# A change to a kernel

A Trainium2 kernel in raw Bass. Each change is traced through the code before it is run; then its result is given, and at the end why.

## The inputs

From the reference program:

~~~python
kernel_name = 'mk_decoder_preln_d1_seqx_r8_6795c0'
~~~

The reference program's inputs, by name, type and shape:

~~~text
x: float32 [128, 64, 128]
ctx_1024: float32 [128, 64, 128]
mask_BxS2_if1: int32 [128, 64]
L0_attn_Wq: float32 [128, 128]
L0_attn_Wk: float32 [128, 128]
L0_attn_Wv: float32 [128, 128]
L0_attn_Wo: float32 [128, 128]
L0_ffn_ln_scale: float32 [128]
L0_ffn_ln_bias: float32 [128]
L0_ffn_gate_w: float32 [8, 128]
L0_ffn_Wg: float32 [8, 128, 256]
L0_ffn_Wu: float32 [8, 128, 256]
L0_ffn_Wd: float32 [8, 256, 128]
L0_ffn_sWg: float32 [128, 256]
L0_ffn_sWu: float32 [128, 256]
L0_ffn_sWd: float32 [256, 128]
~~~

## The kernel

This version passes the check below. Parts that the changes do not touch are left out, as marked.

~~~python
import numpy as np
import concourse.bass as bass
from concourse import mybir
from contextlib import ExitStack
F32 = mybir.dt.float32
BF16 = mybir.dt.bfloat16
F32R = mybir.dt.float32r
I32 = mybir.dt.int32
ALU = mybir.AluOpType
ACT = mybir.ActivationFunctionType
AX = mybir.AxisListType.X
P = 128
SEQS, T, D = 128, 64, 128
TOKENS = SEQS * T
H, DH = 16, 8
HALF = DH // 2
TILES = TOKENS // P
GT = 4
GROUPS = TILES // GT
GS = GT * P // T
GN = GT * P
R, C = 8, 2
NP = GS // 2
RH = R // 2
PN = 2 * R * T
E9 = DH + 1
SHARED_FROM = GROUPS + 2
BEHIND = 4
RING = 4
E, INTER, TOP = 8, 256, 2
CH = INTER // P
LN_EPS, DEN_EPS, TOP_EPS = 1e-5, 1e-6, 1e-5
SCALE = DH ** -0.5
MASKED = -1e9 / SCALE
NEVER = -3e38
REGION = TOKENS + P
TILE_MAX = (TOP * TOKENS + E * (P - 1)) // P
SPARE = TILE_MAX - TOP * TOKENS // P
ROW = D + 2
NOWHERE = 1 << 20
UNROLL = 15
TURNS = TILE_MAX // UNROLL
LAG = 6
E_RING = 6
TILE_BITS = 7
C_STEPS = 21
X_FIRST = 4 * GT
B_LOADS = 4
SET_ZERO, SET_DVE = 9, 8
Y_RING = 4
SB_ALIGN = 32
CONST = {"ident": P, "late": T, "cos": HALF, "turn": C * HALF, "row": RH, "quarter": C, "half": C, "order": E, "before": P,
         "region": E, "place": GT * TOP, "upto": E * E, "tile": TILE_MAX}
CONST_AT = dict(zip(CONST, np.cumsum([0, *CONST.values()])[:-1].tolist()))
CONST_N = sum(CONST.values())
def shape_constants():
    c = np.zeros((P, CONST_N), np.float32)
    def part(name):
        return c[:, CONST_AT[name]:CONST_AT[name] + CONST[name]]
    p = np.arange(P)
    part("ident")[:] = np.eye(P)
    part("late")[:] = np.where((p % T)[:, None] < np.arange(T)[None, :], NEVER, 0.0)
    inv = np.float32(10000.0) ** (-np.arange(HALF, dtype=np.float32) / np.float32(HALF))
    ang = (p % T).astype(np.float32)[:, None] * inv[None, :].astype(np.float32)
    part("cos")[:] = np.cos(ang)
    part("turn")[:] = np.concatenate([-np.sin(ang), np.sin(ang)], axis=1)
    part("row")[:] = (p // DH % RH)[:, None] == np.arange(RH)[None, :]
    part("quarter")[:] = (p // (DH * RH) % C)[:, None] == np.arange(C)[None, :]
    part("half")[:] = (p // T)[:, None] == np.arange(C)[None, :]
    part("order")[:] = np.arange(E, 0, -1)[None, :]
    part("before")[:] = p[:, None] < p[None, :]
    part("region")[:] = np.arange(E)[None, :] * REGION
    n = np.arange(GT * TOP)
    part("place")[:] = p[:, None] + (n // TOP * P + n % TOP * TOKENS)[None, :]
    part("upto")[:] = np.tril(np.ones((E, E))).reshape(1, -1)
    part("tile")[:] = np.arange(TILE_MAX)[None, :]
    return c
def on(g):
    return not isinstance(g, int) or 0 <= g < GROUPS
def since(g, first):
    return not isinstance(g, int) or g >= first
def decoder_block(nc, x, ctx, mask, wq, wk, wv, wo, ln_scale, ln_bias, gate_w, wg, wu, wd, swg, swu, swd,
                  consts, out):
    routed = nc.dram_tensor("routed", [E * REGION + SPARE * P, ROW], F32, kind="Internal").ap()
    mixed = nc.dram_tensor("mixed", [TOP * TOKENS, D], F32, kind="Internal").ap()
    with ExitStack() as stack:
        def sb(name, shape, dt=F32):
            room_of[name] = -(-nc.sbuf_base // SB_ALIGN) * SB_ALIGN
            return stack.enter_context(nc.sbuf_tensor(name, shape, dt))
        def in_room_of(other, name, shape, dt):
            return nc.alloc_sbuf_tensor_at(name, shape, dt, offset=room_of[other])
        room_of = {}
        pair_x = stack.enter_context(nc.psum_tensor("pair_x", [P, PN], F32))
        pair_y = stack.enter_context(nc.psum_tensor("pair_y", [P, PN], F32))
        banks = [pair[:, n * 512:(n + 1) * 512] for pair in (pair_x, pair_y) for n in range(2)]\
            + [stack.enter_context(nc.psum_tensor(f"bank{n}", [P, 512], F32)) for n in range(4, 8)]
        A_O, B_O, FRONT0, FRONT1 = 4, 5, 6, 7
        S_UP, S_O = ((0, 1), (2, 3)), (4, 5)
        F_UP, F_HT, F_X, F_O = (0, 1, 2), (3, 4), 6, (5, 7)
        X = sb("X", [P, TILES, D])
        xfT = sb("xfT", [P, TOKENS])
        con = sb("con", [P, CONST_N])
        wqkvT = sb("wqkvT", [P, 3 * D])
        woT = sb("woT", [P, D])
        gateT = sb("gateT", [P, E])
        gate_sum = sb("gate_sum", [P, E])
        lnp = sb("lnp", [P, 2])
        shared_up_w = sb("shared_up_w", [P, 2, INTER])
        shared_down_w = sb("shared_down_w", [P, CH, D])
        shares = sb("shares", [P, P], BF16)
        before = sb("before", [P, P], BF16)
# ... lines 112 to 132 left out
        Vblk = sb("Vblk", [P, 2, GS, R, C, E9])
        Qblk = sb("Qblk", [P, RING, 2, RH, T])
        Am = sb("Am", [P, 2, 2, 2, RH, T])
# ... lines 136 to 149 left out
        Kblk = sb("Kblk", [P, RING, 2, RH, T])
        Cblk = sb("Cblk", [P, 2, GS, 2, C, RH // 2, 2, E9])
        mx = sb("mx", [P, 2, 2 * R])
        Ex = sb("Ex", [P, 2, 2, 2, RH, T])
        ExT = sb("ExT", [P, 2, 2, R // 2, C, T])
# ... lines 155 to 160 left out
        c_row = sb("c_row", [P, 2, GT, TOP, ROW])
# ... lines 162 to 164 left out
        c_pick = sb("c_pick", [P, TOP, GT, E])
        c_sel = sb("c_sel", [P, GT, E], BF16)
        c_m = sb("c_m", [P, GT])
        c_best = sb("c_best", [P, TOP, GT])
        c_pos = sb("c_pos", [P, GT, E])
        c_hit = sb("c_hit", [P, TOP, GT, E])
        c_at = sb("c_at", [P, GT, TOP])
        c_idx = sb("c_idx", [P, 2, GT, TOP], I32)
        c_place = sb("c_place", [P, GT, TOP])
# ... lines 174 to 195 left out
        f_x = in_room_of("ExT", "f_x", [P, UNROLL, ROW], F32)
# ... lines 197 to 202 left out
        f_sg, f_h, f_hT = (room[:, n * 3 * INTER:(n + 1) * 3 * INTER].rearrange("p (m i) -> p m i", i=INTER)
                           for room, n in ((qk[:, :], 0), (rot[:, :], 0), (Am[:].rearrange("p m i s r n -> p (m i s r n)"), 0)))
        f_y = in_room_of("Ex", "f_y", [P, UNROLL, D], F32)
# ... lines 206 to 228 left out
        mixed_v = mixed.rearrange("(o t p) d -> o p t d", o=TOP, p=P)
# ... lines 230 to 254 left out
        def _(sp):
# ... lines 256 to 295 left out
            for e in range(E):
                at = sp.value_load(t_pad[0:1, e:e + 1], min_val=e * REGION, max_val=e * REGION + TOKENS)
                sp.dma_start(routed[bass.ds(at, P), :], pad[:, :]).then_inc(S["t_padded"], 16)
# ... lines 299 to 301 left out
            for m in range(2):
                sp.wait_ge(c_sc[m], 16 * GT * TOP * (GROUPS // 2))
            def load_tile(t, u):
                at = sp.value_load(t_row[0:1, bass.ds(t * UNROLL + u, 1)], min_val=0,
# ... lines 306 to 308 left out
                sp.dma_start(f_x[:, u, :], routed[bass.ds(at, P), :]).then_inc(f_in[u], 16)
# ... lines 310 to 326 left out
        def _(pe):
# ... lines 328 to 340 left out
                elif since(f, 1):
                    pe.wait_ge(S["a_ph"], 2 * f)
                for t in range(GT):
                    ins = pe.transpose(banks[FRONT0][:, t * P:(t + 1) * P], a_xn[:, t, :], ident)
                ins.then_inc(S["a_xnT_ps"], 1)
            def a_project(f, h):
                if on(h):
                    pe.wait_ge(S["b_cTd"], h + 1)
                elif f >= 1:
                    pe.wait_ge(S["a_ph"], 2 * f)
                pe.wait_ge(S["a_xnTd"], f + 1)
                for m, bank in enumerate((FRONT1, FRONT0)):
                    for t in range(2):
                        n = 2 * m + t
                        ins = pe.matmul(banks[bank][:, t * 2 * D:(t + 1) * 2 * D], a_xnT[:, n * P:(n + 1) * P],
                                        wqkvT[:, 0:2 * D], start=True, stop=True)
                    ins.then_inc(S["a_qk_ps"], 1)
            def a_project_v(f):
                pe.wait_ge(S["a_qkd"], 2 * f + 1)
                for b in range(GS):
                    for c in range(C):
                        ins = pe.matmul(banks[FRONT1][c * T:(c + 1) * T, b * T:(b + 1) * T],
                                        a_xnT[:, b * T:(b + 1) * T],
                                        wqkvT[:, 2 * D:3 * D].rearrange("p (i c x) -> p c i x", i=2, c=C)[:, c],
                                        start=True, stop=True)
                ins.then_inc(S["a_v_ps"], 1)
            def turned_T(bank, a):
                v = rot[:, :].rearrange("p (t a d) -> p t a d", t=GT, a=2)
                w = phi[:, :].rearrange("p (t a d) -> p t a d", t=GT, a=2)
                for t in range(GT):
                    out_t = banks[bank][:, t * P:(t + 1) * P]
                    pe.matmul(out_t, v[:, t, a, :], ident, start=True, stop=False, is_transpose=True)
                    ins = pe.matmul(out_t, w[:, t, a, :], ident, start=False, stop=True, is_transpose=True)
                return ins
            def a_q_T(f, h, c):
                pe.wait_ge(S["a_r1"], f + 1)
                pe.wait_ge(S["a_r2"], 2 * f + 2)
                if on(c):
                    pe.wait_ge(S["c_xfTd"], c + 1)
                elif on(h):
                    pe.wait_ge(S["a_x1"], h + 1)
                else:
                    pe.wait_ge(S["a_vd"], C * f + C)
                turned_T(FRONT1, 0).then_inc(S["a_qT_ps"], 1)
            def a_k_T(f, h, d):
                if on(d):
                    pe.wait_ge(S["c_read"], d + 1)
                elif on(h):
                    pe.wait_ge(S["a_yTd"], h + 1)
                turned_T(FRONT0, 1).then_inc(S["a_kT_ps"], 1)
            def a_scores(a, j, par):
                pe.wait_ge(S["a_qb"], NP * a + j + 1)
                if j == 0:
                    pe.wait_ge(S["a_kcd"], C * a + C)
                if since(a, 2) and not (isinstance(a, int) and NP * (a - 2) + j < 2):
                    pe.wait_ge(S["b_eTd"], NP * (a - 2) + j - 1)
                elif not (isinstance(a, int) and a == 0 and j == 0):
                    pe.wait_ge(S["a_am"], NP * a + j)
                for i in range(2):
                    half = slice(i * T, (i + 1) * T)
                    pe.matmul(banks[i][:, :].rearrange("p (r n) -> p r n", n=T), never[half].rearrange("p c n -> p (c n)"),
                              query[half, :].rearrange("p (o n) -> p o n", o=1).to_broadcast([T, 2 * RH, T]),
                              start=True, stop=False)
                for s in range(2):
                    for i in range(2):
                        half = slice(i * T, (i + 1) * T)
                        ins = pe.matmul(banks[i][:, s * RH * T:(s + 1) * RH * T],
                                        Kc[half, par, 2 * j + s, :, :].rearrange("p c n -> p (c n)"),
                                        Qblk[half, j, s, :, :], start=False, stop=(s == 1))
                ins.then_inc(S["a_s"], 1)
            def a_values(a, j, par):
                pe.wait_ge(S["a_am"], NP * a + j + 1)
                if j == NP // 2:
                    pe.wait_ge(S["a_yd"], 2 * a + 1)
                elif j == 0:
                    if not since(a, 1):
                        pe.wait_ge(S["set_cp"], 3)
                    pe.wait_ge(S["a_vd"], C * a + C)
                    if since(a, 1):
                        pe.wait_ge(S["a_yd"], 2 * a)
                num = banks[A_O][:, j % 2 * H * E9:(j % 2 + 1) * H * E9]\
                    .rearrange("p (i c r e) -> p i c r e", i=2, c=C, e=E9)
                for r in range(R):
                    for s in range(2):
                        ins = pe.matmul(num[s * T:(s + 1) * T, r // RH, :, r % RH, :], Am[:, j % 2, r // RH, s, r % RH, :],
                                        Vblk[:, par, 2 * j + s, r, :, :], start=True, stop=True)
                ins.then_inc(S["a_av"], 1)
            def a_out_T(h, f, d):
                pe.wait_ge(S["a_yd"], 2 * h + 2)
                if on(f):
                    pe.wait_ge(S["a_qkd"], 2 * f + 2)
                elif on(d):
                    pe.wait_ge(S["c_ch"], C_STEPS * d + 1)
                for t in range(GT):
                    ins = pe.transpose(banks[FRONT0][:, t * P:(t + 1) * P], a_y[:, t, :], ident)
                ins.then_inc(S["a_yT_ps"], 1)
            def a_out(h, f):
                if on(f):
                    pe.wait_ge(S["a_vd"], C * f + C)
                else:
                    pe.wait_ge(S["b_cTd"], h + 1)
                pe.wait_ge(S["a_yTd"], h + 1)
                for t in range(GT):
                    ins = pe.matmul(banks[FRONT1][:, t * D:(t + 1) * D], a_yT[:, t * P:(t + 1) * P], woT[:, :],
                                    start=True, stop=True)
                ins.then_inc(S["a_o"], 1)
            def b_ctx_T(h, a):
                pe.wait_ge(S["b_in"], B_LOADS * 16 * (h + 1))
                if not isinstance(h, int) or h >= 1:
                    pe.wait_ge(S["b_qcd"], C * h)
                else:
                    pe.wait_ge(S["a_ph"], 2 * a + 1)
                for b in range(GS // 2):
                    ins = pe.transpose(banks[FRONT1][:, b * P:(b + 1) * P], ctxP[:, b, :], ident)
                ins.then_inc(S["b_cT_ps"], 1)
            def b_norm_T(h, f):
                pe.wait_ge(S["b_xnd"], GT * h + GT)
                if on(f):
                    pe.wait_ge(S["a_ph"], 2 * f + 1)
                for t in range(GT):
                    ins = pe.transpose(banks[FRONT1][:, t * P:(t + 1) * P], b_xn[:, t, :], ident)
                ins.then_inc(S["b_qT_ps"], 1)
            def b_scores(b, j, par):
                pe.wait_ge(S["b_kb"], NP * b + j + 1)
                if j == 0:
                    pe.wait_ge(S["b_qcd"], C * b + C)
                    pe.wait_ge(S["b_bi"], b + 1)
                if not (isinstance(b, int) and b == 0 and j == 0):
                    pe.wait_ge(S["b_sb"], NP * b + j)
                for i in range(2):
                    half = slice(i * T, (i + 1) * T)
                    keys = bias[half, par, 2 * j * T:2 * (j + 1) * T].rearrange("p (s r n) -> p s r n", s=2, r=1)\
                        .to_broadcast([T, 2, RH, T])
                    pe.matmul(banks[2 + i][:, :].rearrange("p (s r n) -> p s r n", s=2, r=RH), shares[half, :], keys,
                              start=True, stop=False)
                for s in range(2):
                    k = 2 * j + s
                    for i in range(2):
                        half = slice(i * T, (i + 1) * T)
                        ins = pe.matmul(banks[2 + i][:, s * RH * T:(s + 1) * RH * T],
                                        Qc[half, par, k, :, :].rearrange("p c n -> p (c n)"), Kblk[half, j, s, :, :],
                                        start=False, stop=(s == 1))
                ins.then_inc(S["b_s"], 1)
            def b_probs_T(b, j, a, a_j):
                pe.wait_ge(S["b_e"], NP * b + j + 1)
                if on(a):
                    pe.wait_ge(S["a_am"], NP * a + a_j + 1)
                else:
                    pe.wait_ge(S["b_eTd"], NP * b + j)
                for s in range(2):
                    for rp in range(R // 2):
                        ins = pe.transpose(banks[s][:, rp * P:(rp + 1) * P],
                                           Ex[:, j % 2, rp // 2, s, rp % 2 * 2:rp % 2 * 2 + 2, :]
                                           .rearrange("p r n -> p (r n)"), ident)
                ins.then_inc(S["b_eT_ps"], 1)
            def b_values(b, j, par):
                pe.wait_ge(S["b_eTd"], NP * b + j + 1)
                if j == NP // 2:
                    pe.wait_ge(S["b_yd"], 2 * b + 1)
                elif j == 0:
                    pe.wait_ge(S["b_cb"], 4 * b + 4)
                    if since(b, 1):
                        pe.wait_ge(S["b_yd"], 2 * b)
                for n in range(R):
                    i, c, r = n // RH, n // 2 % C, n % 2
                    at = j % 2 * H * E9 + n * 2 * E9
                    for s in range(2):
                        ins = pe.matmul(banks[B_O][s * T:(s + 1) * T, at:at + 2 * E9], ExT[:, j % 2, s, 2 * i + r, c, :],
                                        Cblk[:, par, 2 * j + s, i, c, r, :, :].rearrange("p q e -> p (q e)"),
                                        start=True, stop=True)
                ins.then_inc(S["b_av"], 1)
            def c_norm_T(c, h, par):
                pe.wait_ge(S["c_xf"], GT * c + GT)
                if on(h):
                    pe.wait_ge(S["a_x1"], h + 1)
                for t in range(GT):
                    ins = pe.transpose(banks[FRONT1][:, t * P:(t + 1) * P], c_row[:, par, t, 0, 0:D], ident)
                ins.then_inc(S["c_xfT_ps"], 1)
            def c_logits(c, f, d):
                if on(f):
                    pe.wait_ge(S["a_ph"], 2 * f + 2)
                elif on(d):
                    pe.wait_ge(S["c_read"], d + 1)
                pe.wait_ge(S["c_xfTd"], c + 1)
                for t in range(GT):
                    ins = pe.matmul(banks[FRONT0][:, t * E:(t + 1) * E], c_xfT[:, t * P:(t + 1) * P], gateT[:, :],
                                    start=True, stop=True)
                ins.then_inc(S["c_lg_ps"], 1)
            def c_positions(d, h):
                pe.wait_ge(S["c_seld"], d + 1)
                if on(h):
                    pe.wait_ge(S["a_yTd"], h + 1)
                bank = banks[FRONT0]
                pe.matmul(bank[:, 0:GT * E], before[:, :], c_sel[:, :, :].rearrange("p t e -> p (t e)"),
                          start=True, stop=False, skip_group_check=True)
                for t in range(GT - 1):
                    later = GT - 1 - t
                    pe.matmul(bank[:, (t + 1) * E:GT * E], ones[:, :],
                              c_sel[:, t:t + 1, :].to_broadcast([P, later, E]), start=False, stop=False,
                              skip_group_check=True)
                for t in range(GT):
                    ins = pe.matmul(bank[:, GT * E:(GT + 1) * E], ones[:, :], c_sel[:, t, :], start=False,
                                    stop=(t == GT - 1), skip_group_check=True)
                ins.then_inc(S["c_ps"], 1)
            def s_up(i):
                if i == 0:
                    pe.wait_ge(S["s_in"], 3 * 16)
                    pe.wait_ge(S["w_lo"], 1)
                    pe.wait_ge(S["a_yd"], 2 * GROUPS)
                    pe.wait_ge(S["b_eTd"], NP * GROUPS)
                pe.wait_ge(S["s_xl"], i + 1)
                for c in range(CH):
                    if i:
                        pe.wait_ge(S["s_hd"], CH * i + c - 1)
                    for m in range(2):
                        for n, (w_part, x_part) in enumerate(((shared_up_hi, s_x_hi), (shared_up_hi, s_x_lo),
                                                              (shared_up_lo, s_x_hi))):
                            ins = pe.matmul(banks[S_UP[c][m]][:, :], w_part[:, m, c * P:(c + 1) * P],
                                            x_part[:, i % 2, :], start=(n == 0), stop=(n == 2))
                    ins.then_inc(S["s_up"], 1)
            def s_down(i):
                pe.wait_ge(S["s_hd"], CH * i + CH)
                if i >= 2:
                    pe.wait_ge(S["s_ac"], i - 1)
                else:
                    pe.wait_ge(S["b_yd"], 2 * GROUPS)
                for t in range(GT):
                    for c in range(CH):
                        ins = pe.matmul(banks[S_O[i % 2]][:, t * D:(t + 1) * D], s_h[:, i % 2, c, t * P:(t + 1) * P],
                                        shared_down_w[:, c, :], start=(c == 0), stop=(c == CH - 1))
                ins.then_inc(S["s_dn"], 1)
            def step(s, par):
                f, a, h, b, c, d = s + 1, s, s - 1, s - 2, s - 3, s - BEHIND
                odd = 1 - par
                for j in range(NP):
                    last_b, last_j = pair_before(b, j)
                    older_b, older_j = pair_before(last_b, last_j)
                    if on(a):
                        a_scores(a, j, par)
                    if on(older_b):
                        b_values(older_b, older_j, par if j > 1 else odd)
                    if j == 0 and on(h):
                        b_ctx_T(h, a)
                    if j == 0 and on(f):
                        a_norm_T(f, d)
                    if j == 1 and on(h):
                        a_out_T(h, f, d)
                    if j == 2 and on(c):
                        c_norm_T(c, h, odd)
                    if on(b):
                        b_scores(b, j, par)
# ... lines 592 to 630 left out
            def load_expert(t, u):
                at = t_expert[0:1, bass.ds(t * UNROLL + u, 1)]
                pe.reg_load(experts[(t * UNROLL + u) % E_RING], at)
# ... lines 634 to 673 left out
        def _(act):
# ... lines 675 to 728 left out
            def a_mask(a, j):
# ... lines 730 to 732 left out
                act.activation(Am[:, j % 2].rearrange("p i s r n -> p (i s r n)"), pair_x[:, :], ACT.Relu)\
# ... lines 734 to 758 left out
            def b_probs_evac(b, j):
# ... lines 760 to 762 left out
                act.copy(ExT[:, j % 2].rearrange("p s r c q -> p (s r c q)"), pair_x[:, :]).then_inc(S["b_eTd"], 1)
            def c_norm(c, par):
                if since(c, 2):
                    act.wait_ge(c_sc[par], 16 * TOP * GT // 2 * (c - par))
# ... lines 767 to 850 left out
            def tile_end(t, u):
                act.wait_ge(S["f_dn"], t * UNROLL + u + 1)
                act.activation(f_y[:, u, :], banks[F_O[(t * UNROLL + u) % 2]][:, 0:D], ACT.Copy, scale=f_x[:, u, D:D + 1]).then_inc(S["f_yd"], 1)
# ... lines 854 to 863 left out
        def _(pool):
# ... lines 865 to 872 left out
            def carry_wait(u):
                return pool.tensor_tensor(tick[:, u:u + 1], minus_half[:, 0:1], minus_half[:, 0:1], ALU.add)
            rows = row.rearrange("p (s r o) -> p s r o", s=1, o=1).to_broadcast([P, 2, RH, T])
# ... lines 876 to 880 left out
            def c_variance(c):
# ... lines 882 to 886 left out
                pool.tensor_tensor(c_rs2[:, :], c_rs2[:, :], epsilon[:, :], ALU.add).then_inc(S["c_ve2"], 1)
                pool.wait_ge(S["c_ve2"], c + 1)
                pool.tensor_tensor(c_rs2[:, :], c_rs2[:, :], minus_half[:, :], ALU.pow).then_inc(S["c_rsd2"], 1)
            def build(dst, src, j):
                both = src[:, 2 * j * T:2 * (j + 1) * T].rearrange("p (s r n) -> p s r n", s=2, r=1)
                return pool.tensor_tensor(dst[:, j, :, :, :], both.to_broadcast([P, 2, RH, T]), rows, ALU.mult)
# ... lines 893 to 914 left out
                    pool.tensor_tensor(dst[:, :, half, :], src[:, :, 1 - half, :],
                                       turn[:, half * HALF:(half + 1) * HALF].rearrange("p (o f) -> p o f", o=1)
                                       .to_broadcast([P, GT * 2 * H, HALF]),
                                       ALU.mult).then_inc(S["a_r2"], 1)
            def c_scatter(d, par, t):
                if t == 0:
                    pool.wait_ge(S["c_idxd"], d + 1)
                    pool.wait_ge(S["c_cp"], d + 1)
                    pool.wait_ge(S["c_ch"], C_STEPS * d + C_STEPS)
                    if since(d, 1):
                        pool.wait_ge(S["c_tick"], d)
                    carry_wait(1).then_inc(S["c_tick"], 1)
                for n in range(TOP):
                    pool.indirect_dma_start(routed[:, :], bass.IndirectOffsetOnAxis(ap=c_idx[:, par, t, n:n + 1], axis=0),
                                            c_row[:, par, t, n, :], None, bounds_check=E * REGION - 1, oob_is_err=False)\
                        .then_inc(c_sc[par], 16)
            def split_shared_weights():
                pool.wait_ge(S["s_in"], 3 * 16)
                pool.wait_ge(S["a_xnT_ps"], GROUPS)
                pool.wait_ge(S["a_vd"], C * GROUPS)
                pool.tensor_copy(shared_up_hi[:, :, :], shared_up_w[:, :, :]).then_inc(S["w_hi"], 1)
                pool.wait_ge(S["w_hi"], 1)
                pool.tensor_tensor(shared_up_lo[:, :, :], shared_up_w[:, :, :], shared_up_hi[:, :, :], ALU.subtract)\
                    .then_inc(S["w_lo"], 1)
            def split_weights(e):
                pool.wait_ge(S["ffw_in"], (2 + CH) * 16)
                pool.wait_ge(S["s_up"], CH * (WUP_N // GN))
                pool.tensor_copy(wup_hi[:, e, :, :], wup[:, e]).then_inc(S["w_hi"], 1)
                pool.wait_ge(S["w_hi"], e + 2)
                pool.tensor_tensor(wup_lo[:, e, :, :], wup[:, e], wup_hi[:, e, :, :], ALU.subtract).then_inc(S["w_lo"], 1)
            def step(s, par):
                e, f, a, h, b, c, d = s + 2, s + 1, s, s - 1, s - 2, s - 3, s - BEHIND
                odd = 1 - par
                for k in range(GS):
                    if k in (0, 2) and on(a):
                        a_block(a, 2 + k // 2, par)
                    if k == 0 and on(b):
                        b_block(b, 3, par)
                    if k == 2 and on(f):
                        a_rope(f)
                    if k == 2 and on(c):
                        rsqrt(c, c_rs, c_nm, S["c_ve"], S["c_pw"], S["c_rsd"])
                    if k == 4 and on(c):
                        c_variance(c)
                    if k in (3, 5, 7) and on(h):
                        b_block(h, k // 2 - 1, odd)
                    if k == 3 and on(h):
                        b_bias(h, odd)
                    if k == 3 and on(e) and not s_before(s, -1):
                        rsqrt(e, a_rs, a_nm, S["a_ve"], S["a_pw"], S["a_rsd"])
                    if k == 5 and on(h):
                        rsqrt(h, b_rs, b_nm, S["b_ve"], S["b_pw"], S["b_rsd"])
                    if k in (6, 7) and on(f):
                        a_block(f, k - 6, odd)
                    if k < 2 and on(d - 1) and not s_is_last(s - 1):
                        c_scatter(d - 1, odd, k + 2)
                    if s_is_last(s):
                        for t in range(GT if k == 1 else 0):
                            c_scatter(d, par, t)
                    elif k >= 6 and on(d):
                        c_scatter(d, par, k - 6)
                    if isinstance(s, int) and s == GROUPS and k == GS - 1:
                        split_shared_weights()
                    if s_is_last(s):
                        for n in range(max(3 * (k - 2), 0), min(3 * (k - 1), E)):
                            split_weights(n)
            pool.wait_ge(S["set_z"], SET_ZERO - 1)
            rsqrt(0, a_rs, a_nm, S["a_ve"], S["a_pw"], S["a_rsd"])
            pool.wait_ge(S["con_in"], 16)
            for m in range(2):
                for c in range(C):
                    mark = halves[:, c:c + 1].rearrange("p (a o) -> p a o", o=1)
                    pool.tensor_copy(Vblk[:, m, :, :, c, DH], mark.to_broadcast([P, GS, R]))
                    for q in range(2):
                        mark = halves[:, q:q + 1].rearrange("p (a o) -> p a o", o=1)
                        ins = pool.tensor_copy(Cblk[:, m, :, :, c, :, q, DH],
                                               mark.rearrange("p (b i) r -> p b i r", i=1).to_broadcast([P, GS, 2, RH // 2]))
            ins.then_inc(S["set_z"], 1)
            steps(step)
            def tile_scatter(t, u):
                pool.wait_ge(S["f_yd"], t * UNROLL + u + 1)
                pool.indirect_dma_start(mixed[:, :],
                                        bass.IndirectOffsetOnAxis(ap=f_x[:, u, D + 1:D + 2].bitcast(I32), axis=0),
                                        f_y[:, u, :], None, bounds_check=TOP * TOKENS - 1, oob_is_err=False)\
                    .then_inc(f_out[u], 16)
            def slot(t, u):
                tile = tile_of(t, u, LAG)
                if tile:
                    tile_scatter(*tile)
            routed_slots(slot)
        @block.vector
        def _(dve):
            def statistics(i, src, stat, mv, rs, nm, s_st, s_ag, s_ve, s_xn):
                for t in range(GT):
                    dve.bn_stats(stat[:, t, :], src(t)).then_inc(s_st, 1)
                dve.wait_ge(s_st, GT * i + GT)
                if since(i, 1):
                    dve.wait_ge(s_xn, GT * i)
                dve.memset(rs[:, :], LN_EPS)
                for t in range(GT):
                    dve.bn_aggr(mv[:, t, :], stat[:, t, :]).then_inc(s_ag, 1)
                dve.wait_ge(s_ag, GT * i + GT)
                dve.tensor_tensor(rs[:, :], rs[:, :], mv[:, :, 1], ALU.add).then_inc(s_ve, 1)
                dve.tensor_scalar(nm[:, :], mv[:, :, 0], -1.0, None, ALU.mult).then_inc(s_ve, 1)
            def x_tile(i):
                return lambda t: X[:, bass.ds(i * GT + t, 1), :].rearrange("p o d -> p (o d)")
            def a_statistics(f):
                dve.wait_ge(S["x_in2" if since(f, X_FIRST // GT) else "x_in1" if f else "x_in0"], 16)
                statistics(f, x_tile(f), a_stat, a_mv, a_rs, a_nm, S["a_st"], S["a_ag"], S["a_ve"], S["a_xnd"])
            def a_rotate(f):
                dve.wait_ge(S["a_qkd"], 2 * f + 2)
                if since(f, 1):
                    dve.wait_ge(S["a_kcd"], C * f)
                n = GT * 2 * H * 2
                dve.tensor_tensor(rot[:, :].rearrange("p (n f) -> p n f", f=HALF),
                                  qk[:, :].rearrange("p (n f) -> p n f", f=HALF),
                                  cos.rearrange("p (o f) -> p o f", o=1).to_broadcast([P, n, HALF]), ALU.mult)\
                    .then_inc(S["a_r1"], 1)
            def a_feature(f, par):
                dve.wait_ge(S["a_ex"], f + 1)
                if since(f, 2):
                    dve.wait_ge(S["a_qb"], NP * (f - 1))
                for m, (bank, dst) in enumerate(((FRONT1, qT[:, par, :]), (FRONT0, rot[:, 0:GN]))):
                    dve.scalar_tensor_tensor(dst, banks[bank][:, :], 0.0, qk[:, m * GN:(m + 1) * GN], ALU.max, ALU.add)\
                        .then_inc(S["a_ph"], 1)
            def a_divide(g, m):
                dve.wait_ge(S["a_av"], NP * g + (m + 1) * (NP // 2))
                num = banks[A_O][:, 0:2 * H * E9].rearrange("p (t n e) -> p t n e", t=2, e=E9)
                dve.tensor_scalar(a_den[:, :, :], num[:, :, :, DH], DEN_EPS, None, ALU.max).then_inc(S["a_dn"], 1)
                dve.wait_ge(S["a_dn"], 2 * g + m + 1)
                dve.reciprocal(a_rec[:, :, :], a_den[:, :, :]).then_inc(S["a_rc"], 1)
                dve.wait_ge(S["a_rc"], 2 * g + m + 1)
                if m == 0 and since(g, 1):
                    dve.wait_ge(S["a_yT_ps"], g)
                dve.tensor_tensor(a_y[:, 2 * m:2 * m + 2, :].rearrange("p t (n e) -> p t n e", e=DH), num[:, :, :, 0:DH],
                                  a_rec[:, :, :].rearrange("p t (n o) -> p t n o", o=1).to_broadcast([P, 2, H, DH]),
                                  ALU.mult).then_inc(S["a_yd"], 1)
            def a_residual(h):
                dve.wait_ge(S["a_o"], h + 1)
                xs = X[:, group(h), :]
                dve.tensor_tensor(xs, xs, banks[FRONT1][:, :].rearrange("p (t d) -> p t d", t=GT), ALU.add)\
                    .then_inc(S["a_x1"], 1)
                dve.wait_ge(S["a_x1"], h + 1)
            def b_statistics(h):
                statistics(h, x_tile(h), b_stat, b_mv, b_rs, b_nm, S["b_st"], S["b_ag"], S["b_ve"], S["b_xnd"])
            def b_context(h, par):
                dve.wait_ge(S["b_cT_ps"], h + 1)
                dve.wait_ge(S["b_in"], B_LOADS * 16 * (h + 1))
                if since(h, 2):
                    dve.wait_ge(S["b_s"], NP * (h - 1))
                dve.scalar_tensor_tensor(ctxT[:, par, :], maskB[:, :], 0.0, banks[FRONT1][:, :], ALU.not_equal, ALU.mult)\
                    .then_inc(S["b_cTd"], 1)
            def b_shift(b, j):
                dve.wait_ge(S["b_s"], NP * b + j + 1)
                scores = pair_y[:, :].rearrange("p (r n) -> p r n", n=T)
                dve.tensor_reduce(mx[:, j % 2, :], scores, AX, ALU.max).then_inc(S["b_mx"], 1)
                dve.wait_ge(S["b_mx"], NP * b + j + 1)
                if since(b, 1) or j >= 2:
                    dve.wait_ge(S["b_eT_ps"], NP * b + j - 1)
                dve.tensor_tensor(Ex[:, j % 2].rearrange("p i s r n -> p (i s r) n"), scores,
                                  mx[:, j % 2, :].rearrange("p (r o) -> p r o", o=1).to_broadcast([P, 2 * R, T]),
                                  ALU.subtract).then_inc(S["b_sb"], 1)
            def b_divide(g, m):
                dve.wait_ge(S["b_av"], NP * g + (m + 1) * (NP // 2))
                num = banks[B_O][:, 0:2 * H * E9].rearrange("p (t n e) -> p t n e", t=2, e=E9)
                dve.reciprocal(b_rec[:, :, :], num[:, :, :, DH]).then_inc(S["b_rc"], 1)
                dve.wait_ge(S["b_rc"], 2 * g + m + 1)
                quotient = num[:, :, :, 0:DH]
# ... lines 1083 to 1087 left out
                dve.tensor_tensor(xs, xs, quotient, ALU.add).then_inc(S["b_yd"], 1)
# ... lines 1089 to 1110 left out
            def c_best_of(c, n, chain, at):
                chain(dve.tensor_reduce(c_best[:, n, :], c_t[:, :, :], AX, ALU.max), at)
                chain(dve.tensor_tensor(hit, c_t[:, :, :], per_token(c_best[:, n, :]), ALU.is_equal), at + 1)
                chain(dve.tensor_tensor(hit, hit, per_expert(order), ALU.mult), at + 2)
                chain(dve.tensor_reduce(c_m[:, :], hit, AX, ALU.max), at + 3)
                chain(dve.tensor_tensor(c_pick[:, n, :, :], per_expert(order), per_token(c_m[:, :]), ALU.is_equal), at + 4)
            def c_probabilities(d):
                chain = c_chain(d)
                dve.wait_ge(S["c_ex"], GT * d + GT)
                chain(dve.tensor_reduce(c_m[:, :], c_p[:, :, :], AX, ALU.add), 4)
                chain(dve.reciprocal(c_m[:, :], c_m[:, :]), 5)
                chain(dve.tensor_tensor(c_t[:, :, :], c_p[:, :, :], per_token(c_m[:, :]), ALU.mult), 6)
            def c_first(d):
                chain = c_chain(d)
                c_best_of(d, 0, chain, 7)
                chain(dve.scalar_tensor_tensor(c_t[:, :, :], c_pick[:, 0, :, :], -2.0, c_t[:, :, :], ALU.mult, ALU.add), 12)
            def c_second(d):
                c_best_of(d, 1, c_chain(d), 13)
                dve.tensor_tensor(c_sel[:, :, :], c_pick[:, 0, :, :], c_pick[:, 1, :, :], ALU.add).then_inc(S["c_seld"], 1)
            def c_weights(d, par):
                chain = c_chain(d)
                chain(dve.scalar_tensor_tensor(c_m[:, :], c_best[:, 0, :], TOP_EPS, c_best[:, 1, :], ALU.add, ALU.add), 18)
                chain(dve.reciprocal(c_m[:, :], c_m[:, :]), 19)
                dve.tensor_tensor(c_row[:, par, :, :, D].rearrange("p t n -> p n t"), c_best[:, :, :],
                                  c_m[:, :].rearrange("p (o t) -> p o t", o=1).to_broadcast([P, TOP, GT]), ALU.mult)
                chain(dve.tensor_copy(c_row[:, par, :, :, D + 1:ROW].bitcast(I32).rearrange("p t n o -> p t (n o)"),
                                      c_place[:, :, :]), 20)
                chain(dve.tensor_scalar(c_place[:, :, :], c_place[:, :, :], float(GN), None, ALU.add), C_STEPS)
            def c_index(d, par):
                dve.wait_ge(S["c_ps"], d + 1)
                bank = banks[FRONT0]
                dve.tensor_tensor(c_pos[:, :, :], bank[:, 0:GT * E].rearrange("p (t e) -> p t e", e=E),
                                  per_expert(c_base[:, :]), ALU.add).then_inc(S["c_posd"], 1)
                dve.wait_ge(S["c_posd"], d + 1)
                dve.tensor_tensor(c_base[:, :], c_base[:, :], bank[:, GT * E:(GT + 1) * E], ALU.add).then_inc(S["c_read"], 1)
                dve.tensor_tensor(c_hit[:, :, :, :], c_pick[:, :, :, :],
                                  c_pos[:, :, :].rearrange("p (o t) e -> p o t e", o=1).to_broadcast([P, TOP, GT, E]),
                                  ALU.mult).then_inc(S["c_hitd"], 1)
                dve.wait_ge(S["c_hitd"], d + 1)
                dve.tensor_reduce(c_at[:, :, :].rearrange("p t n -> p n t"), c_hit[:, :, :, :], AX, ALU.add)\
# ... lines 1151 to 1159 left out
            def tiles_per_expert():
# ... lines 1161 to 1163 left out
                link(dve.tensor_scalar(t_int[:, :], t_cnt[:, :], float(P - 1), None, ALU.add))
# ... lines 1165 to 1168 left out
                link(dve.tensor_reduce(t_end[:, :], t_sq[:, :, :], AX, ALU.add))
            def tiles(part):
                tile_n = const("tile")[0:1, :]
                by_tile = [1, TILE_MAX, E]
                if part == 0:
                    link(dve.tensor_tensor(t_ge[:, :, :], tile_n.rearrange("p (n o) -> p n o", o=1).to_broadcast(by_tile),
                                           t_end[:, :].rearrange("p (o e) -> p o e", o=1).to_broadcast(by_tile), ALU.is_ge))
                    link(dve.tensor_reduce(t_e[:, :], t_ge[:, :, :], AX, ALU.add))
                elif part == 1:
                    link(dve.tensor_tensor(t_ge[:, :, :], t_ge[:, :, :], nt.to_broadcast(by_tile), ALU.mult))
                    link(dve.tensor_reduce(t_st[:, :], t_ge[:, :, :], AX, ALU.add))
                else:
                    link(dve.tensor_tensor(t_st[:, :], tile_n, t_st[:, :], ALU.subtract))
                    link(dve.tensor_scalar(t_st[:, :], t_st[:, :], float(P), None, ALU.mult))
                    link(dve.scalar_tensor_tensor(t_row[:, :], t_e[:, :], float(REGION), t_st[:, :], ALU.mult, ALU.add))
# ... lines 1184 to 1195 left out
            def s_add(i):
                dve.wait_ge(S["s_dn"], i + 1)
                xs = X[:, group(i), :]
                dve.tensor_tensor(xs, xs, banks[S_O[i % 2]][:, :].rearrange("p (t d) -> p t d", t=GT), ALU.add)\
# ... lines 1200 to 1255 left out
            dve.tensor_copy(before[:, :], const("before")).then_inc(S["set_d"], 1)
            dve.tensor_copy(never[:, :, :], late.rearrange("p (o n) -> p o n", o=1).to_broadcast([P, C, T]))\
                .then_inc(S["set_d"], 1)
            dve.tensor_tensor(query[:, :], ident[:, 0:T], ident[:, T:2 * T], ALU.add).then_inc(S["set_d"], 1)
# ... lines 1260 to 1287 left out
            for i in range(GROUPS):
# ... lines 1289 to 1291 left out
                dve.tensor_tensor(xs, xs, y_in[:, u * GN:(u + 1) * GN], ALU.add).then_inc(S["y_ad"], 1)
                dve.wait_ge(S["y_ad"], i + 1)
                dve.tensor_tensor(xs, xs, y_in2[:, u * GN:(u + 1) * GN], ALU.add).then_inc(S["y_sum"], 1)
# ... lines 1295 to 1315 left out
~~~

## The check

Each version is built for the chip and then run in the instruction-level simulator with its race detector on. The run must end, and the outputs must be finite and agree with the reference within bounds. A version can fail by a data race, a semaphore race, a deadlock, NaN or inf, wrong values, a read of memory that it has not written, or a refusal by the build. The simulator fills memory that was never written with NaN and refuses most reads of bytes that still belong to an earlier tile. The race detector takes semaphore waits and drains, with what follows from them, as order. Queue order serves between TensorE's matmuls and transposes, except in the row-tile case below; on another engine it does not order a compute instruction's write after an earlier compute instruction's read, whatever the distance. It also counts as data races, when nothing orders them, two engines on one PSUM bank and 32-partition quadrant, reads included; two matmuls from different row tiles of one tiling mode into one bank and quadrant; and two Pool instructions in which different Q7 cores both read or both write the same 16 partitions, the cores being counted from each operand's start partition. A wait on an engine's compute instruction covers its earlier compute instructions. Most reads of SBUF or PSUM bytes last written under another tensor's name are refused, padding included.

## Change 1, to the kernel above

~~~diff
--- before.py
+++ after.py
@@ -995,7 +995,7 @@
                 pool.wait_ge(S["f_yd"], t * UNROLL + u + 1)
                 pool.indirect_dma_start(mixed[:, :],
                                         bass.IndirectOffsetOnAxis(ap=f_x[:, u, D + 1:D + 2].bitcast(I32), axis=0),
-                                        f_y[:, u, :], None, bounds_check=TOP * TOKENS - 1, oob_is_err=False)\
+                                        f_y[:, u, :], None, bounds_check=TOP * TOKENS - 1, oob_is_err=False, compute_op=ALU.add)\
                     .then_inc(f_out[u], 16)
             def slot(t, u):
                 tile = tile_of(t, u, LAG)
~~~

### Trace

1. The diff has one hunk, in `tile_scatter` on the Pool queue. `compute_op=ALU.add` joins the call `pool.indirect_dma_start(mixed[:, :], ...)`. The scatter into DRAM tensor `mixed` goes from overwrite to read, add and write. The source `f_y[:, u, :]`, the index `f_x[:, u, D + 1:D + 2].bitcast(I32)`, the bound `TOP * TOKENS - 1` and the semaphore `f_out[u]` are unchanged.

2. Is the operation legal? The Trainium skill ties per-element accumulate during DMA to SWDGE, issued from GpSimd, and this call is on `pool`. `mixed` is declared F32 with shape [TOP*TOKENS, D] = [16384, 128]; `f_y` is F32 with D = 128 per slot. No cast and no transpose is combined with it. Neither endpoint is PSUM. Nothing printed makes the build refuse it, so this closes on the declared dtypes and the issuing engine.

3. Can an index repeat, within a DMA or across DMAs? The destination number travels in column D+1 of each row. It is written by `tensor_copy(c_row[:, par, :, :, D + 1:ROW].bitcast(I32)..., c_place)`. The constant is `p[:, None] + (n // TOP * P + n % TOP * TOKENS)`.
 - For group 0, t = 0, choice 0: rows 0..127. Choice 1: rows 8192..8319.
 - For t = 3, choice 0: rows 384..511.
 - Each group then adds `float(GN)` = 512. Group 7 covers choice-0 rows 3584..4095; group 15, the last, covers 7680..8191, and choice 1 covers 15872..16383.
 Each of the 16384 rows is therefore named once by a real token-choice pair. `c_scatter` moves the whole row, index included, to the expert's region in `routed`. Padding rows come from `pad`; `NOWHERE = 1 << 20` exceeds the bound 16383 and `oob_is_err=False` permits dropping them, though the line filling `pad` is left out. So duplicate accumulation is not the fault: each row receives one addend.

4. Can the added read race with another scatter? TILE_MAX = (16384 + 8*127)//128 = 135, TURNS = 9, UNROLL = 15. The first tile is (t=0, u=0), a middle one (4, 7), the last (8, 14). Their `f_out[u]` increments are 16 each, as before. Tiles u = 0 and u = 1 may be in flight together, and the skill warns that an accumulate's destination is not held between its read and its write. That loses data only on the same bytes, and step 3 gives disjoint rows. Sources are still guarded by `pool.wait_ge(S["f_yd"], t * UNROLL + u + 1)`, 1 for the first tile, 68 for the middle and 135 for the last. No actual row overlap follows, so this suspicion closes on the `place` formula.

5. What value does the accumulate read? `mixed` is created by `nc.dram_tensor("mixed", ..., kind="Internal")`. It is neither an input nor a tensor with given contents. Its only printed writer is `tile_scatter`; `mixed_v` is a view of it. The printed memset-like setup concerns SBUF, and the printed SP padding writes go to `routed`, not to `mixed`. Some SP and setup lines are left out, so an unseen zero fill cannot be excluded absolutely, but no printed line does one. The former overwrite needed none, because step 3 gives every row its one write.

6. Following the first tile: after `f_yd` reaches 1, a valid partition of slot 0 names, say, row r. Nothing printed wrote row r earlier. The simulator holds NaN there, and NaN + `f_y[p, 0, :]` is NaN, stored in row r. Tile (4, 7) and tile (8, 14) do the same to their own rows. Since each row is visited once, no earlier scatter ever supplies a finite value to add to.

7. Does the NaN reach the output? The final loop for i = 0, 7, 15 adds `y_in[:, u * GN:(u + 1) * GN]` and then `y_in2` to `xs`. Their load lines are left out, but `mixed_v` splits exactly the two choices o = 0 and 1, matching those two buffers. NaN survives both additions. Even before that, the accumulated DMA result is itself non-finite.

8. Semaphore counts are not altered: one DMA still gives 16 on the same `f_out[u]`. No wait is added or removed, so neither deadlock nor a semaphore race arises from the hunk.

9. Ranking: the sole fault met is the accumulate onto uninitialised `mixed`, on every schedule, at the first tile with a valid row. Its cause is a read of never-written DRAM; since that memory is filled with NaN, the expected symptom is NaN in the scattered result and then in the output. A report naming the unwritten read is the close alternative; an unseen zero fill would be the only rescue. The forecast is NaN.

Verdict before the run: it produces NaN or inf (chance of passing: 6 in 100).

### Result

The version produced NaN or inf.

~~~text
NonfiniteError: mixed has 65536 nan elements, 100%
~~~

## Trying a fix

Steps 5 and 6 found it: `compute_op=ALU.add` in `tile_scatter` reads `mixed` before anything wrote it. The message's 65536 elements, 100%, equal GN * D = 512 * 128, likely one load of the final sum. A repair must supply zeros ordered before every scatter.

~~~diff
--- before.py
+++ after.py
@@ -228,4 +228,5 @@
         ctx_p = ctx.rearrange("(t s) k d -> (s k) t d", s=2)
         mixed_v = mixed.rearrange("(o t p) d -> o p t d", o=TOP, p=P)
+        mixed_zeroed = stack.enter_context(nc.semaphore())
         def group(i):
             return bass.ds(i * GT, GT)
@@ -294,4 +295,10 @@
                              wd[:, c * P:(c + 1) * P, :].rearrange("e i d -> i e d")).then_inc(S["ffw_in"], 16)
             sp.wait_ge(S["t_ch"], 1)
+            sp.wait_ge(S["con_in"], 16)
+            zero_at = CONST_AT["before"]
+            zero_rows = con[P - 1:P, zero_at:zero_at + D].rearrange("p (o d) -> p o d", o=1).to_broadcast([1, GN, D])
+            for n in range(TOP * GROUPS):
+                sp.dma_start(mixed[n * GN:(n + 1) * GN, :].rearrange("(o r) d -> o r d", o=1), zero_rows)\
+                    .then_inc(mixed_zeroed, 16)
             for e in range(E):
                 at = sp.value_load(t_pad[0:1, e:e + 1], min_val=e * REGION, max_val=e * REGION + TOKENS)
@@ -992,4 +999,5 @@
             ins.then_inc(S["set_z"], 1)
             steps(step)
+            pool.wait_ge(mixed_zeroed, 16 * TOP * GROUPS)
             def tile_scatter(t, u):
                 pool.wait_ge(S["f_yd"], t * UNROLL + u + 1)
~~~

Row 127 of the `before` constant is all zeros, since 127 < n never holds, so 32 DMAs of 512 rows zero all 16384 rows without new SBUF. Pool waits for 512, the full count, before any scatter. SP issues the fill before its tile loads, so no cycle of waits should arise. Risks are one more semaphore, the broadcast source pattern, and whether `con_in` at 16 covers the whole load of `con`. Disjoint rows keep the adds exact. Chance of passing: 80 in 100.

The patched version passed the check.

The run confirms that the zero fill, ordered before the scatters, supplies finite first addends; the patched version was not run on a chip. The patch cures the fault and keeps the accumulate. SP now issues 32 more DMAs before the padding, and every tile scatter waits for all of them. That `con_in` at 16 covers row 127 of `con` was a guess at left-out lines, which the pass bears out. Zeros are not the only repair: without `compute_op=ALU.add` the scatter reads nothing of `mixed`, and that version passes.

## Why change 1 failed

The deciding rules are the check's NaN fill of memory never written, and the Trainium skill's statement in its DMA page that an accumulate reads its destination and writes it later. Before the change the overwrite protected these lines: it read nothing of `mixed`, and each row got its one write.

A chip (not run) has no NaN fill, but the add would still take whatever those DRAM bytes hold, and no printed line zeroes them. The result would be wrong unless they happened to be zero.

The trace in hindsight. The forecast was right, for the right cause. Steps 5 and 6 decided it. Recounted: the row ranges of groups 0, 7 and 15, TILE_MAX 135, TURNS 9, and the waits 1, 68 and 135 all hold. Step 6 says too much of tile (8, 14): TILE_MAX is an upper bound, and by `t_e` and `t_st` a tile past the last one in use starts in the spare rows after `E * REGION`, so whether that tile names any row of `mixed` depends on the routing. The forecast does not rest on it.

Step 5's doubt about an unseen zero fill is settled by the NaN that the message reports in `mixed`, and by the pass of the patched version, which adds such a fill and keeps the accumulate. Step 9's alternative, a report of an unwritten read, did not occur. The pass also settles step 2's question of legality, and agrees with step 4 that the scatters do not disturb one another. Step 7's path into the output rested on left-out load lines, and the message, which names `mixed`, does not show it.

To carry over. When a scatter or store gains an accumulate op, find who initialises its destination and which wait orders that before the first add; an overwrite that reaches every row read later needs no initial value, an accumulate does.
